# A change to a kernel

A Trainium2 kernel in raw Bass. Each change is traced through the code before it is run; then its result is given, and at the end why.

## The kernel

This version passes the check below. Parts that the changes do not touch are left out, as marked.

~~~python
from contextlib import ExitStack
import concourse.bass as bass
from concourse import mybir
F32 = mybir.dt.float32
I32 = mybir.dt.int32
U32 = mybir.dt.uint32
F16 = mybir.dt.float16
ALU = mybir.AluOpType
ACT = mybir.ActivationFunctionType
AX_X = mybir.AxisListType.X
P = 128
EPS = 1e-5
NODE_BLOCK = 125
RUN = 5
WINDOWS = 25
HOT_WINDOWS = 4
STEPS = 25
FIRST_GROUP = 1
HIDDEN = 15
# ... lines 20 to 22 left out
def kernel_body(nc, x, src, dst, dst_src, w_gnn, b_gnn, U_i, V_i, b_i, U_c, V_c, b_c, U_o, V_o, b_o, out):
    N, D = x.shape
    E = src.shape[0]
    H = U_i.shape[1]
    DH = D // P
    HH = H // P
    CHUNKS = N // STEPS
    NB = NODE_BLOCK
    BLOCKS = N // NB
    GROUPS_S = STEPS // RUN
    ROWS = NB // RUN
    EDGE_ROWS = 125
    EDGE_COLS = E // EDGE_ROWS
    WIN_EDGES = P
    NW = BLOCKS * WINDOWS
    WIN_BATCHES = GROUPS_S
    WIN_ROWS = CHUNKS
# ... lines 40 to 52 left out
    x1_dram = nc.dram_tensor("x1_dram", (N, D), F32, kind="Internal").ap()
    ORDER_S = [(FIRST_GROUP + g) % GROUPS_S for g in range(GROUPS_S)]
    ORDER = [RUN * k + s for s in ORDER_S for k in range(RUN)]
    with ExitStack() as ctx:
# ... lines 57 to 62 left out
        x_sb = sb("x_sb", [NB, BLOCKS, D])
# ... lines 64 to 66 left out
        def early(parts, n, dt=F32):
            a = gx_flat[0:parts, at[0]:at[0] + n]
# ... lines 69 to 75 left out
        before = early(EDGE_ROWS, NW)
# ... lines 77 to 87 left out
        assert at[0] <= 2 * RUN * MT * CHUNKS
        at[0] = 2 * RUN * MT * CHUNKS
# ... lines 90 to 92 left out
        at[0] = 2 * RUN * MT * CHUNKS
# ... lines 94 to 98 left out
        inside = early(P, KEYS_WIDE)
        low_key = early(P, KEYS_WIDE)
        at[0] = max(at[0], after_rows)
        U_sb = early(P, DH * 3 * H).rearrange("p (d n h) -> p d n h", d=DH, n=3)
# ... lines 103 to 109 stand in the diff
        line = h_flat[0:NB, 0:BLOCKS * LINE // 2].bitcast(F16).rearrange("p (j f) -> p j f", f=LINE)
        at[0] = 0
        def general(n, dt=F32):
            at[0] += n
            a = h_flat[0:EDGE_ROWS, at[0] - n:at[0]]
# ... lines 115 to 138 left out
        ident = sb("ident", [P, P])
# ... lines 140 to 163 left out
        TB = 2
# ... lines 165 to 173 left out
        gap = sb("gap", [P, 2, HH, CHUNKS - 1])
# ... lines 175 to 177 left out
        bank = [ps(f"bank{i}", [P, 512]) for i in range(8)]
# ... lines 179 to 185 left out
        ps_out = bank[2:5]
# ... lines 187 to 243 left out
        x1_stored = sem("x1_stored")
        z2_ready = sem("z2_ready")
# ... lines 246 to 278 left out
        c_ready = [sem(f"c_ready{i}") for i in range(2)]
# ... lines 280 to 288 left out
        x1_back = sem("x1_back")
        hT_ready = sem("hT_ready")
        out_ready = sem("out_ready")
        out_done = sem("out_done")
        out_again = sem("out_again")
        DONE = 3 * STEPS - RUN * FIRST_GROUP
        LAST_ROUND = DONE - STEPS
        POST = DONE - HIDDEN
        def slot_of(t):
            return (t - 1 + RUN * FIRST_GROUP) % STEPS
        def ends_round(t):
            return slot_of(t) == STEPS - 1 and t < DONE
        def c_before(t):
            return C_START if slot_of(t) == 0 else slot_of(t) % RUN
        def c_after(t):
            return C_START if ends_round(t) else (slot_of(t) + 1) % RUN
        def h_before(t):
            return h_start[:, :, :] if slot_of(t) == 0 else h_after(t - 1)
# ... lines 307 to 325 stand in the diff
        FINISH_AT, NORM_AT, TURN_AT, HIGH_AT, LOW_AT = (17, 2), (10, 3), (8, 3), (12, 3), (1, 4)
        ROUND = 3.0 * 2.0 ** 22
        BATCHES = [(RUN * g + b, min(RUN * g + b + TB, RUN * (g + 1))) for g in range(GROUPS_S)
                   for b in range(0, RUN, TB)]
# ... lines 330 to 332 left out
        def out_group(w):
            j, i = divmod(w, WINDOWS)
            k = next(k for k, e in enumerate(OUT_ENDS) if i < e)
            return j * len(OUT_ENDS) + k, i - OUT_STARTS[k], i == OUT_ENDS[k] - 1
        def gates_at(j, i):
            return [(b, (j0, j1), u) for b, (j0, j1) in enumerate(BATCHES) for u in range(UNITS)
                    if (j, i) == divmod((j1 + 2) * WINDOWS + 20 + 6 * u, WINDOWS)]
        def early_turn(j, i, at_i, behind=0):
            t = j - behind - 3 - RUN
            return t if i == at_i and 1 <= t <= HIDDEN else 0
        E_SEED, E_PRODUCTS, E_GATE, E_OUT, E_OUT_GATE, E_TANH = 1, 4, 8, 12, 15, 19
        E_CELL, E_STATE = (21, 0), (9, 1)
        def tiles_of(eng, one):
            one(0, 0)
            with eng.Fori(0, (EDGE_COLS - 3) // 2) as i:
                one(i * 2 + 1, 1)
                one(i * 2 + 2, 0)
# ... lines 350 to 358 stand in the diff
                    with eng.Fori(0, CHUNKS) as r:
                        rounds(r * STEPS + POST, r + 1)
                if outputs:
                    outputs()
        block = ctx.enter_context(nc.Block())
# ... lines 364 to 370 stand in the diff
            for c in range(BLOCKS // X_CHUNK):
                js = slice(c * X_CHUNK, (c + 1) * X_CHUNK)
                for r in range(RUN):
                    sp.dma_start(x_sb[parts(r), js, :], x_rows[c, r, :, :, :]).then_inc(x_in[c], 16)
            sp.wait_ge(line_ready, BLOCKS)
# ... lines 376 to 395 stand in the diff
                        sp.dma_start(x_sb[parts(r), RUN * k:RUN * (k + 1), :], x_rows[k, r, :, :, :]).then_inc(g_in, 16)
                sp.dma_start(g_dst, dst.rearrange("(r c) -> r c", c=EDGE_COLS)).then_inc(g_in, 16)
                sp.dma_start(g_src, src.rearrange("(r c) -> r c", c=EDGE_COLS)).then_inc(g_in, 16)
# ... lines 399 to 413 stand in the diff
            n_later = len(later)
            nc.gpsimd.iota(row_thr[:, 0:n_later * CHUNKS], pattern=[[RUN, n_later], [STEPS, CHUNKS]],
                           base=RUN * FIRST_GROUP, channel_multiplier=0,
                           allow_small_or_imprecise_dtypes=True).then_inc(iotas, 1)
            nc.gpsimd.iota(row_thr[:, n_later * CHUNKS:NW], pattern=[[RUN, GROUPS_S - n_later], [STEPS, CHUNKS]],
                           base=0, channel_multiplier=0, allow_small_or_imprecise_dtypes=True).then_inc(iotas, 1)
            nc.gpsimd.iota(col_thr[:, 0:n_later], pattern=[[RUN, n_later]], base=RUN * FIRST_GROUP,
                           channel_multiplier=STEPS, allow_small_or_imprecise_dtypes=True).then_inc(iotas, 1)
            nc.gpsimd.iota(col_thr[:, n_later:GROUPS_S], pattern=[[RUN, GROUPS_S - n_later]], base=0,
                           channel_multiplier=STEPS, allow_small_or_imprecise_dtypes=True).then_inc(iotas, 1)
            nc.gpsimd.memset(ones[:, :], 1.0).then_inc(consts, 1)
            nc.gpsimd.memset(ident[:, :], 0.0).then_inc(ident_zero, 1)
            pool.wait_ge(ident_zero, 1)
            nc.gpsimd.affine_select(out=ident[:, :], in_=ident[:, :], compare_op=ALU.not_equal, fill=1.0, base=0,
# ... lines 428 to 435 left out
            for b in range(WIN_BATCHES):
                pool.indirect_dma_start(
                    win_rows[:, b, :], None, dst.rearrange("(r c) -> r c", c=EDGE_COLS),
                    bass.IndirectOffsetOnAxis(ap=row_i[:, b:b + 1].bitcast(U32), axis=0),
                ).then_inc(win_rows_in[b], 16)
            def weights_top(n, n0, n1):
                pool.wait_ge(w_max_ready, n)
                nc.gpsimd.partition_all_reduce(w_top[:, n0:n1], w_max[:, n0:n1], P, bass.bass_isa.ReduceOp.max
# ... lines 444 to 452 left out
            def root(turn, j):
                y, t, v = rstd[:, j:j + 1], newton[:, j:j + 1], var_eps[:, j:j + 1]
                def link(ins):
                    roots[0] += 1
                    ins.then_inc(root_seq, 1)
                    pool.wait_ge(root_seq, roots[0])
                pool.wait_ge(guess_ready, turn + 1)
                for n in range(3):
# ... lines 461 to 463 left out
                    last = nc.gpsimd.tensor_tensor(y, y, t, ALU.mult)
                    if n < 2:
                        link(last)
                last.then_inc(root_ready, 1)
            def early_old_part(t):
# ... lines 469 to 472 left out
                nc.gpsimd.tensor_tensor(hc_w, h16[:, 0, :, :], c_st[:, c_before(t), :, :], ALU.mult).then_inc(e_hc, 1)
# ... lines 474 to 479 left out
            def low_part(q, h, seen):
# ... lines 481 to 483 left out
                nc.gpsimd.tensor_tensor(h16[:, 1, :, c0:c1], h[:, :, c0:c1], h16[:, 0, :, c0:c1],
                                        ALU.subtract).then_inc(lo_ready[q], 1)
# ... lines 486 to 489 left out
            pool.wait_ge(e_hi, HIDDEN)
            for t in range(HIDDEN + 1, DONE + 1):
                n = t - HIDDEN
                if t <= ROUGH:
# ... lines 494 to 497 left out
                    if t == ROUGH:
                        pool.sem_inc(lo_ready[0], n)
                        pool.sem_inc(lo_ready[1], n)
                        low_part(0, h_after(t), n)
# ... lines 502 to 505 left out
                if t < DONE:
                    low_part(0, h_after(t), n)
            def general_block(j):
# ... lines 509 to 511 left out
                def one(e, b):
# ... lines 513 to 516 left out
                    nc.gpsimd.tensor_copy(g_src_now[:, b:b + 1], g_src[:, bass.ds(e, 1)]).then_inc(g_src_copied, 1)
                    pool.wait_ge(g_src_copied, turn + 1)
                    pool.sem_inc(waits_passed)
                    pool.indirect_dma_start(
                        g_rows[:, b, :], None, h_dram,
                        bass.IndirectOffsetOnAxis(ap=g_src_now[:, b:b + 1].bitcast(U32), axis=0),
# ... lines 523 to 525 left out
            def general_blocks():
                for j in range(BLOCKS):
                    general_block(j)
            def run_round(done, starts):
                pool.wait_ge(start_ready, starts)
                pool.sem_inc(waits_passed)
                def step(seen, before, after, c):
                    old_part(0, before, c)
                    low_part(1, before, seen)
                    old_part(1, before, c)
# ... lines 536 to 547 stand in the diff
            act.dma_start(w_sb[:, 0:DH * D].rearrange("p (d h) -> p d h", d=DH),
                          w_gnn.rearrange("(a p) h -> p a h", p=P)).then_inc(w_in, 16)
            with nc.allow_non_contiguous_dma("bias to every partition"):
                act.dma_start(w_sb[:, DH * D:(DH + 1) * D], b_gnn.partition_broadcast(P)).then_inc(w_in, 16)
# ... lines 552 to 561 left out
            def first_norm(j):
# ... lines 563 to 565 left out
                nc.scalar.activation(z[:, j % 4, :], x_sb[:, j, :], ACT.Identity, bias=shift[:, j:j + 1],
# ... lines 567 to 608 left out
            def early_seed(t, m0, m1):
# ... lines 610 to 618 left out
                nc.scalar.activation(ps_early[:, 0:(m1 - m0) * CHUNKS].rearrange("p (m k) -> p m k", k=CHUNKS),
                                     gx[:, slot_of(t), m0:m1, :], ACT.Copy).then_inc(e_seed, 1)
# ... lines 621 to 625 left out
            def early_tanh(t):
                act.wait_ge(e_c, t)
                nc.scalar.activation(tc_w, c_st[:, c_after(t), :, :], ACT.Tanh, scale=0.5).then_inc(e_tc, 1)
            act.wait_ge(consts, 7)
            for j in range(BLOCKS + LAG):
                for i in range(WINDOWS):
                    w = j * WINDOWS + i
                    if j < BLOCKS and out_group(w)[2]:
                        group, last, _ = out_group(w)
# ... lines 635 to 673 left out
            def seed_ig(q, s):
                c0, c1 = COLS[q]
                n = c1 - c0
                nc.scalar.activation(ps_g[q][:, 0:2 * HH * n].rearrange("p (m k) -> p m k", k=n),
                                     gx[:, bass.ds(s, 1), 0:2 * HH, c0:c1], ACT.Copy).then_inc(ig_seed[q], 1)
            def seed_o(q, s):
                c0, c1 = COLS[q]
                n = c1 - c0
                nc.scalar.activation(ps_x[q][:, 0:HH * n].rearrange("p (m k) -> p m k", k=n),
                                     gx[:, bass.ds(s, 1), 2 * HH:MT, c0:c1], ACT.Copy).then_inc(o_seed[q], 1)
# ... lines 684 to 697 left out
            def cell_tanh(q, turn, c, c0, c1):
                act.wait_ge(c_ready[q], turn)
# ... lines 700 to 737 left out
            def general_blocks():
# ... lines 739 to 773 left out
        def _(pe):
            pe.wait_ge(consts, 7)
            pe.wait_ge(before_ready, 1)
            for b in range(WIN_BATCHES):
                mm = nc.tensor.matmul(bank[7][0:WIN_ROWS, b:b + 1], before[:, b * WIN_ROWS:(b + 1) * WIN_ROWS],
                                      ones[0:EDGE_ROWS, 0:1], start=True, stop=True)
            mm.then_inc(before_ps, 1)
            for j in range(BLOCKS + 2):
                if j < BLOCKS:
# ... lines 783 to 785 left out
                    for d in range(DH):
                        mm = nc.tensor.transpose(bank[5 + j % 2][:, d * NB:(d + 1) * NB],
                                                 z[:, j % 4, d * P:(d + 1) * P], ident[0:NB, 0:NB])
                    mm.then_inc(zT_ps, 1)
                if j >= 2:
# ... lines 791 to 798 left out
                    parts = [(d, w_part, z_part) for w_part, z_part in PRODUCTS for d in range(DH)]
                    for n, (d, w_part, z_part) in enumerate(parts):
                        mm = nc.tensor.matmul(bank[t % 2][0:NB, 0:D], zT[:, t % 3, z_part, d, :],
                                              W16[:, w_part, d, :], start=False, stop=(n == len(parts) - 1))
                    mm.then_inc(line_ps, 1)
            pe.wait_ge(edges_f, 1)
            for a in range(2):
                for b in range(WIN_BATCHES):
                    mm = nc.tensor.transpose(edges_at(a, b), win_edges_f[:, a, b, :], ident[0:WIN_ROWS, 0:WIN_ROWS])
            mm.then_inc(edges_ps, 1)
# ... lines 809 to 813 left out
            def turn_z2(t):
                pe.wait_ge(z2_ready, t + 1)
                if t >= 1:
                    pe.wait_ge(z2T_ready, t)
                for d in range(DH):
                    mm = nc.tensor.transpose(ps_zT[:, d * NB:(d + 1) * NB], z2[:, t % 2, d * P:(d + 1) * P],
                                             ident[0:NB, 0:NB])
                mm.then_inc(z2T_ps, 1)
            tile = 0
            def gates_x(n_blocks, buf, turned):
# ... lines 824 to 829 left out
                parts = [(d, w_part, z_part) for w_part, z_part in PRODUCTS for d in range(DH)]
                for half in range(2):
                    m = tile % MT
                    for n, (d, w_part, z_part) in enumerate(parts):
                        mm = nc.tensor.matmul(ps_gates[:, half * TB * NB:half * TB * NB + n_blocks * NB],
# ... lines 835 to 838 left out
                mm.then_inc(gx_ps, 1)
            def early_products(t, m0, m1):
# ... lines 841 to 846 left out
                for m in range(m0, m1):
                    for d in range(HH):
                        mm = nc.tensor.matmul(ps_early[:, (m - m0) * CHUNKS:(m - m0 + 1) * CHUNKS],
                                              V16[:, 0, d, m * P:(m + 1) * P], h16[:, 0, d, :], start=False,
                                              stop=(d == HH - 1), skip_group_check=True)
                mm.then_inc(e_ps, 1)
            pe.wait_ge(keys_ready, 1)
            pe.wait_ge(line_ready, BLOCKS)
            for j in range(BLOCKS + LAG):
                for i in range(WINDOWS):
# ... lines 857 to 867 left out
                    if (j, i) == (RUN + 3, WINDOWS - 1):
                        pe.wait_ge(uv_split, 6)
                        nc.tensor.matmul(ps_early[:, 0:2 * HH * CHUNKS], V16[:, 0, 0, 0:P],
                                         V16[:, 0, 0, 0:2 * HH * CHUNKS], start=True, stop=True).then_inc(bits_early, 1)
# ... lines 872 to 880 left out
                    if 0 <= t < BLOCKS:
# ... lines 882 to 885 left out
                        mm = sums(t, s)
                        if s == BLOCKS - 1:
                            mm.then_inc(sum_ps, 1)
# ... lines 889 to 894 left out
            pe.wait_ge(e_gate, 2 * HIDDEN)
            pe.wait_ge(x1_ready, BLOCKS)
            for q, (c0, c1) in enumerate(COLS):
                for to, m in ((ps_g[q], 2 * HH), (ps_x[q], HH)):
                    mm = nc.tensor.matmul(to[:, 0:m * (c1 - c0)], V16[:, 0, 0, 0:P], V16[:, 0, 0, 0:m * (c1 - c0)],
                                          start=True, stop=True)
            mm.then_inc(bits_set, 1)
            def multiply(q, m0, m1, to, part, last):
# ... lines 903 to 905 left out
                for m in range(m0, m1):
                    for d in range(HH):
                        mm = nc.tensor.matmul(
                            to[:, (m - m0) * n:(m - m0 + 1) * n], V16[:, v_part, d, m * P:(m + 1) * P],
                            h16[:, h_part, d, c0:c1], start=False,
                            stop=(last and d == HH - 1), skip_group_check=True)
                return mm
# ... lines 913 to 919 left out
            def full_products(q, turn, hi_seen, lo_seen):
# ... lines 921 to 924 left out
                pe.wait_ge(o_seed[q], turn)
                for part in PRODUCTS[:2]:
                    multiply(q, 2 * HH, MT, ps_x[q], part, False)
                pe.wait_ge(lo_ready[q], lo_seen)
# ... lines 929 to 947 stand in the diff
                    if t <= ROUGH:
# ... lines 949 to 956 stand in the diff
                turn_block = BLOCKS + j
                bank_sum = ps_sum[turn_block % 2]
                pe.wait_ge(x1_ready, turn_block - 1)
                run = j // G_RUN * G_RUN
                def one(e, b):
# ... lines 962 to 968 left out
                    first, last = (isinstance(e, int) and e == v for v in (0, EDGE_COLS - 1))
                    nc.tensor.matmul(bank_sum[:, 0:D + 1], g_hot[:, b, :], g_rows[:, b, D:2 * D + 1],
                                     start=first, stop=False, skip_group_check=True)
                    nc.tensor.matmul(bank_sum[:, 0:D], g_hot[:, b, :], g_rows[:, b, 0:D],
                                     start=False, stop=last, skip_group_check=True).then_inc(g_used, 1)
# ... lines 974 to 981 left out
            def general_blocks():
                for j in range(BLOCKS):
                    general_block(j)
                for q, (c0, c1) in enumerate(COLS):
                    for to, m in ((ps_g[q], 2 * HH), (ps_x[q], HH)):
                        mm = nc.tensor.matmul(to[:, 0:m * (c1 - c0)], V16[:, 0, 0, 0:P],
                                              V16[:, 0, 0, 0:m * (c1 - c0)], start=True, stop=True)
                mm.then_inc(bits_set, 1)
            def run_round(done, starts):
                def step(seen, turn):
                    full_products(0, turn, seen, seen)
                    full_products(1, turn, seen, turn)
                for r in range(RUN):
                    step(done + (starts + r), done + (1 + r))
                with pe.Fori(1, GROUPS_S) as s:
# ... lines 997 to 1004 stand in the diff
            seq = [0]
            def flat(w):
                return w[:, :, :, :].rearrange("p d n h -> p (d n h)")
            linked = [dve_seq]
            def counted_op(ins):
                ins.then_inc(linked[0], 1)
                seq[0] += 1
            def settle():
                dve.wait_ge(linked[0], seq[0])
            def link(ins):
                counted_op(ins)
                settle()
            def to_root(j0, j1):
                return nc.vector.tensor_scalar(var_eps[:, j0:j1], mv[:, j0:j1, 1], EPS, None, ALU.add)
            sqrts = [0]
            def rounded(t):
                link(nc.vector.tensor_scalar(t, t, ROUND, None, ALU.add))
                link(nc.vector.tensor_scalar(t, t, ROUND, None, ALU.subtract))
            def floor_of(to, t, n):
                link(nc.vector.tensor_scalar(to, t, 1.0 / n, -(n - 1) / (2.0 * n), ALU.mult, ALU.add))
                rounded(to)
            def places(node, win, chunk, part):
                floor_of(win, node, RUN)
                floor_of(chunk, win, RUN)
                floor_of(part, chunk, ROWS)
                for to, by, of in ((node, -float(RUN), win), (win, -float(RUN), chunk), (chunk, -float(ROWS), part),
                                   (win, float(RUN), part)):
                    link(nc.vector.scalar_tensor_tensor(out=to, in0=of, scalar=by, in1=to, op0=ALU.mult, op1=ALU.add))
# ... lines 1033 to 1040 left out
            def chunk_stats(j):
                if j % X_CHUNK == 0:
                    dve.wait_ge(x_in[j // X_CHUNK], 16 * RUN)
                nc.vector.bn_stats(stats[:, j, :], x_sb[:, j, :]).then_inc(stats_ready, 1)
# ... lines 1045 to 1074 left out
            def scales(n0, n1, top, times):
# ... lines 1076 to 1078 left out
                nc.vector.tensor_scalar(w_unscale[:, n0:n1].bitcast(I32), w_exp[:, n0:n1], -float(top << 23), None,
                                        ALU.add).then_inc(unscales_ready, 1)
                nc.vector.tensor_scalar(w_scale[:, n0:n1].bitcast(I32), w_exp[:, n0:n1], -1.0,
                                        float((127 + 127 + top) << 23), ALU.mult, ALU.add).then_inc(scales_ready, 1)
# ... lines 1083 to 1096 left out
            def split_bias():
# ... lines 1098 to 1102 left out
                nc.vector.scalar_tensor_tensor(out=b16[:, :], in0=b_parts[:, 1, :], scalar=ident[0:2, 1:2],
                                               in1=b_parts[:, 0, :], op0=ALU.mult, op1=ALU.add).then_inc(b_split, 1)
# ... lines 1105 to 1131 left out
            for c in range(BLOCKS // X_CHUNK):
                for j in range(c * X_CHUNK, (c + 1) * X_CHUNK + (4 if (c + 1) * X_CHUNK == BLOCKS else 0)):
# ... lines 1134 to 1136 left out
                    if j == 1:
                        dve.wait_ge(w_hi, 1)
                        dve.wait_ge(consts, 7)
                        nc.vector.scalar_tensor_tensor(out=W16[:, 1, :, :],
                                                       in0=w_sb[:, 0:DH * D].rearrange("p (d h) -> p d h", d=DH),
                                                       scalar=w_scale[:, 0:1], in1=W16[:, 0, :, :], op0=ALU.mult,
                                                       op1=ALU.subtract).then_inc(w_split, 1)
                        split_bias()
                        window_starts()
                    if j >= 2 and j - 2 < BLOCKS:
                        t = j - 2
                        dve.wait_ge(zT_hi, t + 1)
                        nc.vector.tensor_tensor(zT[:, t % 3, 1, :, :],
                                                bank[5 + t % 2][:, 0:DH * NB].rearrange("p (d n) -> p d n", d=DH),
                                                zT[:, t % 3, 0, :, :], ALU.subtract).then_inc(zT_ready, 1)
                    if j >= 4:
                        t = j - 4
                        dve.wait_ge(line_hi, t + 1)
                        nc.vector.tensor_tensor(line[:, t, 0:D], bank[t % 2][0:NB, 0:D], line[:, t, D:2 * D],
                                                ALU.subtract).then_inc(line_ready, 1)
# ... lines 1157 to 1166 left out
            cols = [slice(0, n_first), slice(n_first, NW)]
# ... lines 1168 to 1187 left out
            def finish(j, turn):
# ... lines 1189 to 1195 left out
                nc.vector.scalar_tensor_tensor(out=x_sb[:, j, :], in0=ps_sum[turn % 2][0:NB, 0:D], scalar=inv[:, 0:1],
                                               in1=x_sb[:, j, :], op0=ALU.mult, op1=ALU.add).then_inc(x1_ready, 1)
# ... lines 1198 to 1201 left out
                nc.vector.tensor_scalar(rstd[:, j:j + 1].bitcast(I32), var_eps[:, j:j + 1].bitcast(I32), -0.5,
                                        float(RSQRT_GUESS), ALU.mult, ALU.add).then_inc(guess_ready, 1)
            def second_norm(j, turn):
# ... lines 1205 to 1207 left out
                nc.vector.tensor_scalar(z2[:, turn % 2, :], x_sb[:, j, :], mv[:, j, 0:1], rstd[:, j:j + 1],
                                        ALU.subtract, ALU.mult).then_inc(z2_ready, 1)
            def second_low(turn, buf, pos):
                dve.wait_ge(z2T_hi, turn + 1)
                nc.vector.tensor_tensor(z2T[:, buf, 1, :, pos, :],
                                        ps_zT[:, 0:DH * NB].rearrange("p (d n) -> p d n", d=DH),
                                        z2T[:, buf, 0, :, pos, :], ALU.subtract).then_inc(z2T_ready, 1)
            def count_covered():
# ... lines 1216 to 1221 left out
                nc.vector.tensor_reduce(covered[:, :], inside, AX_X, ALU.add).then_inc(covered_ready, 1)
# ... lines 1223 to 1239 left out
            def early_cell(t):
# ... lines 1241 to 1246 left out
                nc.vector.scalar_tensor_tensor(out=c_st[:, c_after(t), :, :], in0=hc_w, scalar=0.5, in1=ig_w,
                                               op0=ALU.mult, op1=ALU.add).then_inc(e_c, 1)
            def early_state(t):
                dve.wait_ge(e_tc, t)
                nc.vector.scalar_tensor_tensor(out=h16[:, 0, :, :], in0=gate_w[:, 2 * HH:MT, :], scalar=1.0, in1=tc_w,
                                               op0=ALU.add, op1=ALU.mult).then_inc(e_hi, 1)
            for j in range(BLOCKS + LAG):
                for i in range(WINDOWS):
# ... lines 1255 to 1270 left out
                    if j in (3, 4, 5) and i in (4, 12, 20) and 0 <= (j - 4) * 3 + (4, 12, 20).index(i) + 1 < 6:
# ... lines 1272 to 1274 left out
                        nc.vector.scalar_tensor_tensor(out=w16[:, 1, :, m * H:(m + 1) * H], in0=w_from[:, :, m, :],
                                                       scalar=w_scale[:, 1 + u:2 + u],
                                                       in1=w16[:, 0, :, m * H:(m + 1) * H], op0=ALU.mult,
                                                       op1=ALU.subtract).then_inc(uv_split, 1)
                    if (j, i) == (RUN + 3, 0):
                        nc.vector.memset(c_st[:, :, :, :], 0.0).then_inc(e_start, 1)
# ... lines 1281 to 1298 left out
            def cell(q, turn, c, c0, c1):
                dve.wait_ge(ig_ready[q], turn)
                nc.vector.scalar_tensor_tensor(out=c_st[:, c, :, c0:c1], in0=hc[:, q, :, 0:c1 - c0], scalar=0.5,
                                               in1=ig[:, q, :, 0:c1 - c0], op0=ALU.mult, op1=ALU.add
                                               ).then_inc(c_ready[q], 1)
# ... lines 1304 to 1306 left out
            def seed_o(q, t):
                c0, c1 = COLS[q]
                n = c1 - c0
                if t > HIDDEN + 1:
                    dve.wait_ge(o_gate[q], t - 1 - HIDDEN)
                nc.vector.tensor_copy(ps_x[q][:, 0:HH * n].rearrange("p (m k) -> p m k", k=n),
                                      gx[:, slice(slot_of(t), slot_of(t) + 1), 2 * HH:MT, c0:c1]).then_inc(o_seed[q], 1)
            def state_next(q, t):
                c0, c1 = cols_after(t, q)
                n = c1 - c0
                h = h_after(t)
                dve.wait_ge(tc_ready[q], t - HIDDEN)
                full_next = t >= ROUGH
                by = ROUGH - HIDDEN if t == ROUGH else 1
# ... lines 1321 to 1325 left out
                dve.wait_ge(o_ps[q], t - HIDDEN)
# ... lines 1327 to 1337 left out
                elif full_next:
                    state(1, h[:, :, c0:c1], n).then_inc(h_ready[1], by)
            edges_set = [0]
            def counted_edge(ins):
# ... lines 1342 to 1353 stand in the diff
            dve.wait_ge(bits_set, 1)
            for q in range(2):
                seed_o(q, HIDDEN + 1)
            for t in range(HIDDEN + 1, DONE + 1):
                n = t - HIDDEN
                def cell_after(q):
                    cell(q, n, c_after(t), *cols_after(t, q))
                if t <= ROUGH:
                    for q in range(2):
                        new_part(q, n)
                        cell_after(q)
                    for q in range(2):
# ... lines 1366 to 1385 stand in the diff
                                    ).then_inc(near_ready, 1)
            dve.wait_ge(near_ps, 1)
            link(nc.vector.tensor_scalar(far_f[:, :], ps_one[0:1, 0:1], float(P * 2 * HH * (CHUNKS - 1)), None,
                                         ALU.is_lt))
            link(nc.vector.tensor_tensor(far_f[:, :], far_f[:, :], open_f[:, :], ALU.max))
            nc.vector.tensor_copy(far_i[:, :], far_f[:, :]).then_inc(far_ready, 1)
            def general_block(j):
                link(nc.vector.tensor_scalar(g_rel, g_key, -float(j * P), None, ALU.add))
                def one(e, b):
# ... lines 1395 to 1398 left out
                    nc.vector.tensor_scalar(g_hot[:, b, :], iota[0:EDGE_ROWS, :, 0], g_rel[:, bass.ds(e, 1)], None,
# ... lines 1400 to 1406 left out
            def general_blocks():
# ... lines 1408 to 1410 left out
                for of, row_length in ((g_src, NB), (g_dst, P)):
                    link(nc.vector.tensor_copy(g_rel, of))
                    places(g_rel, g_win, g_chunk, g_part)
                    link(nc.vector.scalar_tensor_tensor(out=g_key, in0=g_chunk, scalar=float(RUN), in1=g_rel,
                                                        op0=ALU.mult, op1=ALU.add))
                    link(nc.vector.scalar_tensor_tensor(out=g_key, in0=g_win, scalar=float(row_length), in1=g_key,
                                                        op0=ALU.mult, op1=ALU.add))
                    if of is g_src:
                        nc.vector.tensor_copy(g_src, g_key).then_inc(g_rows_ready, 1)
# ... lines 1420 to 1426 stand in the diff
            def run_round(done, starts):
# ... lines 1428 to 1434 stand in the diff
                nc.vector.tensor_copy(c_st[:, C_START, :, 1:CHUNKS], c_st[:, STEPS % RUN, :, 0:CHUNKS - 1]
                                      ).then_inc(start_ready, 1)
                for q, (c0, c1) in enumerate(COLS):
                    dve.wait_ge(h_ready[q], done + starts)
                    nc.vector.tensor_scalar(h16[:, 0, :, c0:c1], h_start[:, :, c0:c1], 1.0, None, ALU.mult
# ... lines 1440 to 1442 left out
                def step(q, turn, h, c):
                    c0, c1 = COLS[q]
                    new_part(q, turn)
                    cell(q, turn, c, c0, c1)
                    dve.wait_ge(tc_ready[q], turn)
                    state(q, h16[:, 0, :, c0:c1], c1 - c0).then_inc(hi_ready[q], 1)
# ... lines 1449 to 1465 stand in the diff
def kernel(**inputs):
    import numpy as _np
    import concourse.bacc as _bacc
# ... lines 1469 to 1485 left out
~~~

## The check

Each version is built for the chip and then run in the instruction-level simulator with its race detector on. The run must end, and the outputs must be finite and agree with the reference within bounds. A version can fail by a data race, a semaphore race, a deadlock, NaN or inf, wrong values, a read of memory that it has not written, or a refusal by the build. The simulator fills memory that was never written with NaN and refuses most reads of bytes that still belong to an earlier tile.

## Change 1, to the kernel above

~~~diff
--- before.py
+++ after.py
@@ -103,7 +103,7 @@
         V_sb = early(P, HH * 3 * H).rearrange("p (d n h) -> p d n h", d=HH, n=3)
         assert at[0] <= STEPS * MT * CHUNKS
         h_flat = sb("h_flat", [P, BLOCKS * LINE // 2])
-        h_states = h_flat[:, 0:STEPS * H // P * CHUNKS].rearrange("p (s m k r) -> p s m k r", s=GROUPS_S, m=HH, r=RUN)
+        h_states = h_flat[:, 0:STEPS * HH * CHUNKS].rearrange("p (t m k) -> p t m k", t=STEPS, m=HH)
         h_start = sb("h_start", [P, HH, CHUNKS])
         C_START = RUN
         c_st = sb("c_st", [P, RUN + 1, HH, CHUNKS])
@@ -307,19 +307,19 @@
         def h_after(t):
             if ends_round(t):
                 return h_start[:, :, :]
-            return h_states[:, slot_of(t) // RUN, :, :, slot_of(t) % RUN]
+            return h_states[:, slot_of(t), :, :]
         def cols_after(t, q):
             c0, c1 = COLS[q]
             return (c0 + 1, min(c1 + 1, CHUNKS)) if ends_round(t) else (c0, c1)
-        def h_step(s, r):
-            return h_states[:, bass.ds(s, 1), :, :, r].rearrange("p s m k -> p (s m) k")
-        def out_at(t):
-            g, k = divmod(t - LAST_ROUND - RUN - 1, RUN)
-            blocks = [RUN * k + g] if t > LAST_ROUND + RUN and t <= DONE else []
-            if t == DONE:
-                blocks += [RUN * k + GROUPS_S - 1 for k in range(RUN)]
-            return blocks
-        OUT_ORDER = [RUN * k + s for s in range(GROUPS_S) for k in range(RUN)]
+        def h_step(t):
+            return h_states[:, bass.ds(t, 1), :, :].rearrange("p t m k -> p (t m) k")
+        def out_parts(t, q):
+            step = t - LAST_ROUND - (2 if q == 1 else 3)
+            parts = [(step, 1 - q)] if step >= 0 else []
+            if (t, q) == (DONE, 1):
+                parts += [(STEPS - 2, 1), (STEPS - 1, 0), (STEPS - 1, 1)]
+            return parts
+        OUT_ALL = [(step, d) for step in range(STEPS) for d in range(HH)]
         PRODUCTS = [(0, 0), (1, 0), (0, 1)]
         LAG = 4
         SUM_AFTER = WINDOWS + 3
@@ -350,9 +350,11 @@
             one(EDGE_COLS - 2, 1)
             one(EDGE_COLS - 1, 0)
         uv_parts = [(n, u, w, w16) for u, (w, w16) in enumerate(((U_sb, U16), (V_sb, V16))) for n in range(3)]
-        def where_far(eng, general_blocks, rounds, outputs):
+        def where_far(eng, general_blocks, rounds, outputs, first=None):
             eng.wait_ge(far_ready, 1)
             with eng.If(eng.value_load(far_i[0:1, 0:1], min_val=0, max_val=1) > 0):
+                if first:
+                    first()
                 with eng.If(eng.value_load(open_i[0:1, 0:1], min_val=0, max_val=1) > 0):
                     general_blocks()
                 if rounds:
@@ -364,7 +366,8 @@
         @block.sync
         def _(sp):
             x_rows = x.rearrange("(k i s r) d -> k r i s d", k=RUN, i=ROWS, r=RUN)
-            out_rows = out.rearrange("(k i s r) d -> s r i k d", k=RUN, i=ROWS, r=RUN)
+            x1_rows = x1_dram.rearrange("(k i s r) d -> s r i k d", k=RUN, i=ROWS, r=RUN)
+            out_steps = out.rearrange("(c t) d -> c t d", t=STEPS)
             def parts(r):
                 return slice(r, NB, RUN)
             sp.dma_start(dst_rows, dst.rearrange("(r c) -> r c", c=EDGE_COLS)).then_inc(dst_rows_in, 16)
@@ -376,20 +379,24 @@
             sp.dma_start(h_dram.rearrange("(j p) f -> p j f", p=NB), line).then_inc(line_stored, 16)
             def store_x1(g):
                 s = ORDER_S[g]
-                sp.dma_start(x1_dram.rearrange("(p j) d -> p j d", p=NB)[:, s::RUN, :], x_sb[:, s::RUN, :]
-                             ).then_inc(x1_stored, 16)
+                for r in range(RUN):
+                    sp.dma_start(x1_rows[s, r, :, :, :], x_sb[parts(r), s::RUN, :]).then_inc(x1_stored, 16)
+            def load_x1():
+                sp.dma_start(x_sb[:, :, :], x1_dram.rearrange("(c t) d -> c t d", t=STEPS)).then_inc(x1_back, 16)
             for g in range(GROUPS_S):
                 sp.wait_ge(x1_ready, RUN * (g + 1))
                 store_x1(g)
-            def store_out(s, k0, k1, done):
-                for r in range(RUN):
-                    sp.dma_start(out_rows[s, r, :, k0:k1, :], x_sb[parts(r), RUN * k0 + s:RUN * (k1 - 1) + s + 1:RUN, :]
-                                 ).then_inc(done, 16)
-            pieces = [(s, 0, RUN) for s in range(GROUPS_S - 1)] + [(GROUPS_S - 1, 0, 3), (GROUPS_S - 1, 3, RUN)]
-            for s, k0, k1 in pieces:
-                sp.wait_ge(out_ready, RUN * s + k1)
-                store_out(s, k0, k1, out_done)
-            sp.wait_ge(out_done, 16 * RUN * len(pieces))
+            sp.wait_ge(x1_stored, 16 * BLOCKS)
+            sp.wait_ge(z2_ready, BLOCKS)
+            load_x1()
+            def store_out(t0, t1, done):
+                sp.dma_start(out_steps[:, t0:t1, :], x_sb[:, t0:t1, :]).then_inc(done, 16)
+            pieces = [(0, 5), (5, 10), (10, 15), (15, 20), (20, 23), (23, 24), (24, 25)]
+            for t0, t1 in pieces:
+                sp.wait_ge(out_ready, HH * t1)
+                store_out(t0, t1, out_done)
+            def all_out():
+                sp.wait_ge(out_done, 16 * len(pieces))
             def general_blocks():
                 for k in range(RUN):
                     for r in range(RUN):
@@ -399,15 +406,16 @@
                 sp.wait_ge(x1_ready, 2 * BLOCKS)
                 for g in range(GROUPS_S):
                     store_x1(g)
-                sp.wait_ge(x1_stored, 2 * 16 * GROUPS_S)
+                sp.wait_ge(x1_stored, 2 * 16 * BLOCKS)
                 sp.wait_ge(gx_ready, MT * (len(BATCHES) + BLOCKS))
             def outputs():
-                sp.dma_start(x_sb[:, :, :], x1_dram.rearrange("(p j) d -> p j d", p=NB)).then_inc(x1_back, 16)
+                load_x1()
                 for s in range(GROUPS_S):
-                    sp.wait_ge(out_ready, BLOCKS + RUN * (s + 1))
-                    store_out(s, 0, RUN, out_again)
-                sp.wait_ge(out_again, 16 * RUN * GROUPS_S)
-            where_far(sp, general_blocks, None, outputs)
+                    sp.wait_ge(out_ready, HH * (STEPS + RUN * (s + 1)))
+                    store_out(RUN * s, RUN * (s + 1), out_again)
+                sp.wait_ge(out_again, 16 * GROUPS_S)
+            where_far(sp, general_blocks, None, outputs, all_out)
+            all_out()
         @block.gpsimd
         def _(pool):
             later = list(range(FIRST_GROUP, GROUPS_S))
@@ -536,12 +544,11 @@
                     low_part(0, after, seen + 1)
                 low_part(0, h_start[:, :, :], done + starts)
                 for r in range(RUN):
-                    step(done + (starts + r), h_states[:, 0, :, :, r - 1] if r else h_start[:, :, :],
-                         h_states[:, 0, :, :, r], r if r else C_START)
+                    step(done + (starts + r), h_states[:, r - 1, :, :] if r else h_start[:, :, :],
+                         h_states[:, r, :, :], r if r else C_START)
                 with pool.Fori(1, GROUPS_S) as s:
                     for r in range(RUN):
-                        step(s * RUN + (done + (starts + r)), h_step(s, r - 1) if r else h_step(s - 1, RUN - 1),
-                             h_step(s, r), r)
+                        step(s * RUN + (done + (starts + r)), h_step(s * RUN + (r - 1)), h_step(s * RUN + r), r)
             where_far(pool, general_blocks, run_round, None)
         @block.scalar
         def _(act):
@@ -929,19 +936,15 @@
                 multiply(q, 0, 2 * HH, ps_g[q], PRODUCTS[2], True).then_inc(ig_ps[q], 1)
                 multiply(q, 2 * HH, MT, ps_x[q], PRODUCTS[2], True).then_inc(o_ps[q], 1)
             outs = [0]
-            def turn_out(j, states):
-                s, k = j % RUN, j // RUN
+            def turn_out(step, d, states):
                 n = outs[0]
                 outs[0] += 1
                 for q in range(2):
                     pe.wait_ge(h_ready[q], states)
                 if n >= len(ps_out):
                     pe.wait_ge(out_ready, n - len(ps_out) + 1)
-                for d in range(HH):
-                    mm = nc.tensor.transpose(
-                        ps_out[n % len(ps_out)][0:NB, d * P:(d + 1) * P],
-                        h_states[:, s, d, ROWS * k:ROWS * (k + 1), :].rearrange("p i r -> p (i r)"), ident[:, :])
-                mm.then_inc(hT_ready, 1)
+                nc.tensor.transpose(ps_out[n % len(ps_out)][0:CHUNKS, 0:P], h_states[:, step, d, :], ident[:, :]
+                                    ).then_inc(hT_ready, 1)
             for t in range(HIDDEN + 1, DONE + 1):
                 n = t - HIDDEN
                 for q in range(2):
@@ -949,8 +952,8 @@
                         rough_products(q, n)
                     else:
                         full_products(q, n, n - 1, n)
-                for j in out_at(t):
-                    turn_out(j, LAST_ROUND + RUN * (j % RUN + 1) - HIDDEN)
+                    for step, d in out_parts(t, q):
+                        turn_out(step, d, LAST_ROUND + step + 1 - HIDDEN)
             pe.wait_ge(near_ready, 1)
             nc.tensor.matmul(ps_one[0:1, 0:1], near[:, :], ones[:, 0:1], start=True, stop=True).then_inc(near_ps, 1)
             def general_block(j):
@@ -997,8 +1000,8 @@
                     for r in range(RUN):
                         step(s * RUN + (done + (starts + r)), s * RUN + (done + (1 + r)))
             def outputs():
-                for j in OUT_ORDER:
-                    turn_out(j, POST + CHUNKS * (STEPS + 1))
+                for step, d in OUT_ALL:
+                    turn_out(step, d, POST + CHUNKS * (STEPS + 1))
             where_far(pe, general_blocks, run_round, outputs)
         @block.vector
         def _(dve):
@@ -1342,12 +1345,14 @@
                 ins.then_inc(edge_set, 1)
                 edges_set[0] += 1
             outs = [0]
-            def add_out(j):
+            def add_out(step, d):
                 n = outs[0]
                 outs[0] += 1
                 dve.wait_ge(hT_ready, n + 1)
-                nc.vector.scalar_tensor_tensor(out=x_sb[:, j, :], in0=ps_out[n % len(ps_out)][0:NB, 0:H], scalar=0.5,
-                                               in1=x_sb[:, j, :], op0=ALU.mult, op1=ALU.add).then_inc(out_ready, 1)
+                cols = slice(d * P, (d + 1) * P)
+                nc.vector.scalar_tensor_tensor(out=x_sb[:, step, cols], in0=ps_out[n % len(ps_out)][0:CHUNKS, 0:P],
+                                               scalar=0.5, in1=x_sb[:, step, cols], op0=ALU.mult, op1=ALU.add
+                                               ).then_inc(out_ready, 1)
             dve.wait_ge(line_stored, 16)
             dve.wait_ge(sum_ps, BLOCKS)
             link(nc.vector.memset(h_start[:, :, 0:1], 0.0))
@@ -1366,20 +1371,27 @@
                         state_next(q, t)
                         seed_o(q, t + 1)
                     continue
+                if t == LAST_ROUND + 2:
+                    dve.wait_ge(x1_back, 16)
                 for q in range(2):
                     new_part(q, n)
                     cell_after(q)
+                    if t < DONE:
+                        for step, d in out_parts(t, q):
+                            add_out(step, d)
+                    elif q == 1:
+                        for half in range(2):
+                            dve.wait_ge(c_ready[half], n)
+                        counted_op(nc.vector.tensor_tensor(gap[:, 1, :, :], c_st[:, c_after(DONE), :, 0:CHUNKS - 1],
+                                                           c_st[:, C_START, :, 1:CHUNKS], ALU.subtract))
                     state_next(q, t)
-                if t == LAST_ROUND + RUN:
-                    dve.wait_ge(x1_stored, 16 * GROUPS_S)
-                for j in out_at(t):
-                    add_out(j)
+            for q in range(2):
+                for step, d in out_parts(DONE, q):
+                    add_out(step, d)
             for q in range(2):
                 dve.wait_ge(h_ready[q], POST)
-            counted_op(nc.vector.tensor_tensor(gap[:, 0, :, :], h_after(DONE)[:, :, 0:CHUNKS - 1],
-                                               h_start[:, :, 1:CHUNKS], ALU.subtract))
-            link(nc.vector.tensor_tensor(gap[:, 1, :, :], c_st[:, c_after(DONE), :, 0:CHUNKS - 1],
-                                         c_st[:, C_START, :, 1:CHUNKS], ALU.subtract))
+            link(nc.vector.tensor_tensor(gap[:, 0, :, :], h_after(DONE)[:, :, 0:CHUNKS - 1],
+                                         h_start[:, :, 1:CHUNKS], ALU.subtract))
             link(nc.vector.tensor_tensor(gap[:, :, :, :], gap[:, :, :, :], gap[:, :, :, :], ALU.mult))
             link(nc.vector.tensor_scalar(gap[:, :, :, :], gap[:, :, :, :], STATE_TOL ** 2, None, ALU.is_le))
             nc.vector.tensor_reduce(near[:, :], gap[:, :, :, :].rearrange("p a m k -> p (a m k)"), AX_X, ALU.add
@@ -1420,7 +1432,7 @@
                         dve.wait_ge(g_rows_ready, 1)
                 for j in range(BLOCKS):
                     general_block(j)
-                nc.vector.memset(h_states[:, GROUPS_S - 1, :, :, RUN - 1], 0.0).then_inc(starts_zero, 1)
+                nc.vector.memset(h_states[:, STEPS - 1, :, :], 0.0).then_inc(starts_zero, 1)
                 nc.vector.memset(c_st[:, :, :, :], 0.0).then_inc(starts_zero, 1)
                 dve.wait_ge(starts_zero, 2)
                 linked[0], seq[0] = dve_seq, chain
@@ -1428,7 +1440,7 @@
                 for q in range(2):
                     dve.wait_ge(h_ready[q], done + starts - 1)
                 dve.wait_ge(lo_ready[0], done + starts - 1)
-                last = h_states[:, GROUPS_S - 1, :, :, RUN - 1]
+                last = h_states[:, STEPS - 1, :, :]
                 for q, (c0, c1) in enumerate(COLS):
                     k0 = max(c0, 1)
                     nc.vector.tensor_copy(h_start[:, :, k0:c1], last[:, :, k0 - 1:c1 - 1]).then_inc(h_ready[q], 1)
@@ -1449,17 +1461,17 @@
                     state(q, h[:, :, c0:c1], c1 - c0).then_inc(h_ready[q], 1)
                 for r in range(RUN):
                     for q in range(2):
-                        step(q, done + (1 + r), h_states[:, 0, :, :, r], (r + 1) % RUN)
+                        step(q, done + (1 + r), h_states[:, r, :, :], (r + 1) % RUN)
                 with dve.Fori(1, GROUPS_S) as s:
                     for r in range(RUN):
                         for q in range(2):
-                            step(q, s * RUN + (done + (1 + r)), h_step(s, r), (r + 1) % RUN)
+                            step(q, s * RUN + (done + (1 + r)), h_step(s * RUN + r), (r + 1) % RUN)
             def outputs():
                 for q in range(2):
                     dve.wait_ge(h_ready[q], POST + CHUNKS * (STEPS + 1))
-                dve.wait_ge(x1_back, 16)
-                for j in OUT_ORDER:
-                    add_out(j)
+                dve.wait_ge(x1_back, 32)
+                for step, d in OUT_ALL:
+                    add_out(step, d)
             where_far(dve, general_blocks, run_round, outputs)
 _INS = ['x', 'src', 'dst', 'L0_gnn_weight', 'L0_gnn_bias', 'L0_ffn_U_i', 'L0_ffn_V_i', 'L0_ffn_b_i',
         'L0_ffn_U_c', 'L0_ffn_V_c', 'L0_ffn_b_c', 'L0_ffn_U_o', 'L0_ffn_V_o', 'L0_ffn_b_o']
~~~

### Trace

1. The diff, hunk by hunk.
- `h_states` goes from (s, m, k, r) to (t, m, k) over the same words of `h_flat`.
- `h_after` and `h_step` index by step. `out_at` and `OUT_ORDER` become `out_parts` and `OUT_ALL`.
- `where_far` gains `first`, called inside the far branch.
- SP: `x1_rows` and `out_steps` views. The x1 store is five DMAs per group. `load_x1` runs in the main path (`x1_back`). Output pieces are by step, and the `out_done` wait moves into `all_out`.
- SP far path: new counts for `x1_stored`, `out_ready`, `out_again`.
- Pool: new state indices in `run_round`.
- PE: `turn_out(step, d)` makes one transpose into `ps_out`, called inside the q loop.
- DVE: `add_out(step, d)`. The `x1_back` wait is at `LAST_ROUND + 2`, the c part of `gap` moves up, the last adds follow the loop, and memset, copy and `x1_back` 32 are re-indexed.

2. Sizes. The old `turn_out` cut k over RUN pieces of ROWS = 25, so CHUNKS = 125, N = 3125, BLOCKS = 25 = STEPS. `V16[:, 0, 0, 0:2 * HH * CHUNKS]` must lie within 3H columns and one 512-word output bank; HH = 2 gives 500 of 768, HH = 1 gives 250 of 384, so that line alone allows either. The one transpose `d * P` pair per block with `1 - q` needs HH = 2. `gates_at` and six `uv_parts` do not fix H; `(4, 12, 20)` with `m * H` does not either. The two-part `zT` packing, where `bank[5 + j % 2]` holds DH*NB, allows DH up to 4. The exact value is in unprinted shapes; HH = 2 is consistent with every line, and the rest takes it.

3. `h_states` has 25*2*125 = 6250 words, as before. `h_after` gives [128, 2, 125]. `h_step(s * RUN + (r - 1))` at s=1, r=0 is index 4; at s=4, r=4 the current index is 24, in bounds. `(t m)` merges with t of size 1. Row 0 of a round comes from `h_start`, as before. The memset of index 24 covers words 6000 to 6250, inside the former group-4 range and after every `general_block(j)`.

4. Node mapping. n = ((k*25+i)*5+s)*5+r, so chunk c = 25k+i and step t = 5s+r. `x_sb[parts(r), s::RUN, :]` is (i, k, d) and `x1_rows[s, r]` is (i, k, d): both [25, 5, D]. DRAM is then in node order. `"(c t) d -> c t d"` loads [125, 25, D], exactly `x_sb`, now x_sb[c, t]. `out_steps` matches it. The transpose of `h_states[:, step, d, :]`, [128, 125], with the full identity gives [125, 128], chunks on partitions. The add to `x_sb[:, step, cols]` therefore has matching rows and columns.

5. Does `load_x1` overwrite `x_sb` too soon? SP first waits `x1_ready` 25, then `x1_stored` 16*25 = 400; stores number 5*5, each +16, so 400 is the full total and no partial sum is trusted. The Trainium skill's DMA page says only the complete count means that all data landed, and that is what is awaited. The remaining reader is `second_norm`, which increments `z2_ready` once per turn; `sp.wait_ge(z2_ready, BLOCKS)` covers 25. The statistics read precedes it through `mv`. The same waits close the DRAM read-after-write.

6. Does DVE add too soon? First add: `out_parts(47, 1)`, since LAST_ROUND = 45 and DONE = 70. `if t == LAST_ROUND + 2` is t=47, ahead of it, and waits 16 of the only load so far. The second load follows SP's `far_ready` wait, which DVE raises later, so those increments cannot meet the first wait. The removed DVE wait on `x1_stored` is implied by the load.

7. Order of parts. t=47: q=1 gives (0,0). t=48: q=0 gives (0,1), q=1 gives (1,0). t=69: (21,1), (22,0). t=70: (22,1), then (23,0), (23,1), (24,0), (24,1). Count 1 + 2*23 + 3 = 50. DVE uses the same order, with t=70 taken after its loop. `pieces` wait 10, 20, 30, 40, 46, 48, 50, which match complete steps.

8. State counts. Slot `step` is made at t = 46+step, where `h_ready` becomes 31+step; `turn_out` waits `LAST_ROUND + step + 1 - HIDDEN` = 31+step. Step 24 waits 55, after t=70. `slot_of(70)` is 24 and `ends_round` is false, so it is in `h_states`. ROUGH is unprinted; the old outputs needed all of this round's fp32 states, hence ROUGH is at most 46 and DVE's `continue` skips no part.

9. Can PE and DVE block each other? At t=47 DVE adds after `new_part(1)`, which needs `ig_ps[1]`; PE follows that with the o matmuls and part 0, waiting only for `h_ready` 31 from t=46. The matmuls' `o_seed` and `lo_ready` come before the `ig_ps` increment, so they are already met. Part n waits `out_ready` n-2. n=3 (t=49, q=0) needs the add of t=47. n=45 (t=70, q=0) needs 43, added at t=68. n=47 needs 45, from t=69. n=48 needs 46, DVE's first add after the loop, and by then PE has issued all products of t=70, so `state_next` can finish. No cycle.

10. PSUM reuse: three banks rotate; transpose n follows add n-3 by `out_ready`, and DVE reads after `hT_ready` n+1. The bank list `bank[2:5]` is unchanged; use starts four steps earlier, inside the same rough-free round. The definitions of `ps_g` and `ps_x` are left out.

11. Early `gap[:, 1]`. It reads slot `c_after(70)` = 0 and C_START. DVE waits both `c_ready[half]` at 55, which closes the same-engine read-after-write. C_START was last written at t=45, with columns 1 up. `counted_op` is covered by the later `link`, whose `settle` waits the full `seq`; then the square reads both halves. The h half still follows `h_ready` POST.

12. Far branch. SP calls `all_out` first: 16*7 = 112, so no store still reads `x_sb` when the reload or `load_x1` writes it, and `out` is rewritten only afterwards. The stores' `out_ready` 50 covers DVE's adds. The general path waits `x1_stored` 800 = 2*400. `x1_back` 32 is two full loads. `out_ready` 50+10(s+1) ends at 100, `out_again` at 80 for five. PE and DVE counters continue at 50 alike. The final `all_out` keeps the near path waiting for its stores.

13. Operand rules: DVE takes one PSUM input and one SBUF input; both are fp32 and start at partition 0. DMAs touch only SBUF and DRAM with partitions in dim 0 and few descriptors.

14. Weighing. No fault was found. The riskiest new access is the mid-kernel reload of `x_sb`, closed by `sp.wait_ge(z2_ready, BLOCKS)` together with the full `x1_stored` count. What remains is unprinted lines: other `x1_stored` waits and bank sharing. The version is expected to pass.

Verdict before the run: it passes the check (chance of passing: 88 in 100).

### Result

The version passed the check.

## Why change 1 passed

A near version failed with a data race:

~~~text
PsumBankConflict: PSUM bank conflict (core 0): PE WRITE(bank2) and the earlier DVE READ(bank2) both use PSUM bank 2, partitions 0-31, and nothing orders them: the earlier instruction is DVE instruction #933 and engine PE is only synchronized with DVE instructions through #930.
[cut]
~~~

From that version to this one:

~~~diff
--- before.py
+++ after.py
@@ -942,8 +942,8 @@
                 for q in range(2):
                     pe.wait_ge(h_ready[q], states)
-                if d == 0 and n >= HH * len(ps_out):
-                    pe.wait_ge(out_ready, n - HH * (len(ps_out) - 1))
-                nc.tensor.transpose(ps_out[n // HH % len(ps_out)][0:CHUNKS, d * P:(d + 1) * P],
-                                    h_states[:, step, d, :], ident[:, :]).then_inc(hT_ready, 1)
+                if n >= len(ps_out):
+                    pe.wait_ge(out_ready, n - len(ps_out) + 1)
+                nc.tensor.transpose(ps_out[n % len(ps_out)][0:CHUNKS, 0:P], h_states[:, step, d, :], ident[:, :]
+                                    ).then_inc(hT_ready, 1)
             for t in range(HIDDEN + 1, DONE + 1):
                 n = t - HIDDEN
@@ -1351,5 +1351,5 @@
                 dve.wait_ge(hT_ready, n + 1)
                 cols = slice(d * P, (d + 1) * P)
-                nc.vector.scalar_tensor_tensor(out=x_sb[:, step, cols], in0=ps_out[n // HH % len(ps_out)][0:CHUNKS, cols],
+                nc.vector.scalar_tensor_tensor(out=x_sb[:, step, cols], in0=ps_out[n % len(ps_out)][0:CHUNKS, 0:P],
                                                scalar=0.5, in1=x_sb[:, step, cols], op0=ALU.mult, op1=ALU.add
                                                ).then_inc(out_ready, 1)
~~~

The easiest place to break is the hand-over of `ps_out` between PE and DVE. `out_parts` now splits a step: at t=47 only (0,0) is turned, at t=48 (0,1) and (1,0). `hT_ready` rises per half, so DVE may read half 0 before half 1 is written.

The passing version gives every half its own bank, `ps_out[n % len(ps_out)]`, and waits `out_ready` to n-2 from n=3 on. That covers add n-3, the bank's last read.

The near version used `n // HH % len(ps_out)`, so n=0 and n=1 both lay in bank2, in different columns. It waited only under `d == 0 and n >= HH * len(ps_out)`, so half 1 never waited. Its message reports a PE write against an earlier DVE read of bank2, with PE synchronized only through #930 and the read at #933. The pair is likely transpose n=1 against add n=0.

The deciding rule is in the Trainium skill's PSUM page and the message alike: two engines on one bank and quadrant must be ordered, even at disjoint columns. The old kernel raised `hT_ready` once, after both halves.

The trace in hindsight. The forecast was right. Step 10 decided it: "transpose n follows add n-3 by `out_ready`", one bank per half. Recounted: 1 + 2*23 + 3 = 50 parts, pieces at 10, 20, 30, 40, 46, 48, 50, and n=48 needs 46 adds, all as steps 7 and 9 state. Step 14 ranked the `x_sb` reload as riskiest; the near run shows that the bank hand-over was the fragile spot. Step 8's bound on ROUGH, step 2's shapes and step 10's bank sharing rested on left-out lines. The pass settles other `x1_stored` waits and bank sharing for the checker only; for the chip both are not run.

To carry over. When one PSUM result is split into parts that are produced and consumed separately, check each part's write against the other engine's read of the same bank and partitions, even at disjoint columns; each such write and read must be ordered, one way or the other, or go to different banks or quadrants.
